# A change to a kernel

A Trainium2 kernel in raw Bass. Each change is traced through the code before it is run; then its result is given, and at the end why.

## The inputs

From the reference program:

~~~python
kernel_name = 'mk_conv_seq_d4_conv_nchw192_85d34d'
~~~

The reference program's inputs, by name, type and shape:

~~~text
x: float32 [4, 192, 56, 56]
L0_conv_bn_gamma: float32 [192]
L0_conv_bn_beta: float32 [192]
L0_conv_qkv_w: float32 [576, 192]
L0_conv_qkv_b: float32 [576]
L0_conv_dm_w: float32 [49, 64, 7, 7]
L0_conv_dm_b: float32 [49]
L0_conv_rel_bias: float32 [49, 6]
L0_conv_proj_w: float32 [192, 192]
L0_conv_proj_b: float32 [192]
L0_conv_c1_w: float32 [768, 192]
L0_conv_c1_b: float32 [768]
L0_conv_c2_w: float32 [192, 768]
L0_conv_c2_b: float32 [192]
L1_conv_wg1: float32 [32, 192]
L1_conv_bn2_g: float32 [32]
L1_conv_bn2_b: float32 [32]
L1_conv_bn2_m: float32 [32]
L1_conv_bn2_v: float32 [32]
L1_conv_wg2: float32 [32, 32]
L1_conv_bg2: float32 [32]
L1_conv_beta: float32 [1]
L1_conv_w1d: float32 [192, 192, 3]
L1_conv_b1d: float32 [192]
L1_conv_bn1_g: float32 [192]
L1_conv_bn1_b: float32 [192]
L1_conv_bn1_m: float32 [192]
L1_conv_bn1_v: float32 [192]
L2_conv_n1g: float32 [192]
L2_conv_n1b: float32 [192]
L2_conv_qkv_w: float32 [576, 192]
L2_conv_qkv_b: float32 [576]
L2_conv_temp: float32 [6, 1, 1]
L2_conv_rpb: float32 [225, 6]
L2_conv_proj_w: float32 [192, 192]
L2_conv_proj_b: float32 [192]
L2_conv_hft_w: float32 [192, 1, 3, 3]
L2_conv_hft_b: float32 [192]
L2_conv_n2g: float32 [192]
L2_conv_n2b: float32 [192]
L2_conv_fc1_w: float32 [768, 192]
L2_conv_fc1_b: float32 [768]
L2_conv_sgn_g: float32 [384]
L2_conv_sgn_b: float32 [384]
L2_conv_sg_w: float32 [384, 1, 3, 3]
L2_conv_sg_b: float32 [384]
L2_conv_fc2_w: float32 [192, 384]
L2_conv_fc2_b: float32 [192]
L3_conv_ln_w: float32 [192]
L3_conv_ln_b: float32 [192]
L3_conv_in_proj_w: float32 [384, 192]
L3_conv_conv_w: float32 [192, 1, 3, 3]
L3_conv_conv_b: float32 [192]
L3_conv_x_proj_w: float32 [4, 20, 192]
L3_conv_dt_proj_w: float32 [4, 192, 12]
L3_conv_dt_proj_b: float32 [4, 192]
L3_conv_A_log: float32 [4, 192, 4]
L3_conv_Ds: float32 [4, 192]
L3_conv_out_norm_w: float32 [192]
L3_conv_out_norm_b: float32 [192]
L3_conv_out_proj_w: float32 [192, 192]
~~~

## The kernel

This version passes the check below. Parts that the changes do not touch are left out, as marked.

~~~python
from contextlib import ExitStack, contextmanager
import concourse.bass as bass
from concourse import mybir
F32 = mybir.dt.float32
BF16 = mybir.dt.bfloat16
ALU = mybir.AluOpType
ACT = mybir.ActivationFunctionType
AX = mybir.AxisListType
B, C, H, W = 4, 192, 56, 56
N = H * W
G = 96
NCH = 7
CH = 8 * W
PW = 62
# ... lines 15 to 17 left out
PLACE = [0, 1, 2, 0, 1, 2, 3]
# ... lines 19 to 33 left out
def before(b, c, n, per=1):
# ... lines 35 to 51 left out
F = 4 * C
# ... lines 53 to 55 left out
NF = 32
ROUND = 1.5 * 2.0 ** 23
HEADS = 6
WS = 8
STEP = 6
NR = 10
SN = WS * PW
ON = STEP * PW
NP = NR // 2
HID = 4 * C
# ... lines 66 to 69 left out
SLAG = 5
KD, NST, RANK = 4, 4, 12
NBC = 2 * KD * NST
# ... lines 73 to 92 left out
def before(b, c, n, per=1):
# ... lines 94 to 99 left out
    def sem(name):
        held.append(nc.alloc_semaphore(name))
        return held[-1]
# ... lines 103 to 105 left out
def batchnorm_qkv(nc, x, gamma, beta, qkv_wT, qkv_b, qkvp):
    with ExitStack() as ctx:
        sb = lambda name, shape, dt=F32: ctx.enter_context(nc.sbuf_tensor(name, shape, dt))
        sem = ctx.enter_context(stage_semaphores(nc))
# ... lines 110 to 119 left out
        bias = sb("a_bias", [G, 6])
        zero = sb("a_zero", [G, B * 2, 3 * PW])
# ... lines 122 to 125 left out
        par_loaded = sem("a_par_loaded")
# ... lines 127 to 136 left out
        stored = [sem(f"a_stored{i}") for i in range(2)]
        block = ctx.enter_context(nc.Block())
        xv = x.rearrange("b (g p) h w -> b p g (h w)", g=2)
        qv = qkvp.rearrange("t (b g p) h w -> t b p g (h w)", b=B, g=2)
        @block.sync
        def _(sp):
# ... lines 143 to 150 left out
            for t in range(3):
                for r in (0, PW - 3):
                    dst = qkvp[t].rearrange("(n p) h w -> p n (h w)", p=G)[:, :, r * PW:(r + 3) * PW]
# ... lines 154 to 246 left out
def window_attention(nc, qkvp, dm_wT, dm_b, rel_bias, sel, ident, att):
    with ExitStack() as ctx:
        sb = lambda name, shape, dt=F32: ctx.enter_context(nc.sbuf_tensor(name, shape, dt))
        pt = lambda name, dt=F32, n=512: ctx.enter_context(nc.psum_tensor(name, [128, n], dt))
        sem = ctx.enter_context(stage_semaphores(nc))
# ... lines 252 to 278 left out
        cleared = sem("b_cleared")
# ... lines 280 to 303 left out
        stored = sem("b_stored")
# ... lines 305 to 307 left out
        av = att.rearrange("(u r) n -> u r n", r=128)
# ... lines 309 to 314 left out
        def _(sp):
            sp.wait_ge(cleared, 2)
# ... lines 317 to 326 left out
            def part(ua, uc):
# ... lines 328 to 330 left out
                for j in range(4):
                    if uc is not None:
# ... lines 333 to 336 left out
                        for t in range(2):
                            for s in range(2):
                                sp.dma_start(qk[o][64 * s + 32 * t:64 * s + 32 * t + 32, :, :].rearrange("p h w -> p (h w)"),
                                             qv[t, hidx, :, s * PW:(s + 61) * PW]).then_inc(qk_loaded[o], 16)
                    if ua is not None:
                        for c in ((), (0,), (1, 2), (3, 4, 5, 6))[j]:
                            sp.wait_ge(combined, NCH * ua + c + 1)
                            sp.dma_start(av[ua, :, c * CH:(c + 1) * CH], accg[:, c * CH:(c + 1) * CH]).then_inc(stored, 16)
            run(sp, part)
            sp.wait_ge(stored, 16 * NCH * NU)
# ... lines 347 to 406 left out
        def _(a):
            a.wait_ge(bias_ready, 1)
            def part(ua, uc):
# ... lines 410 to 413 left out
                for slot in range(SLOTS):
# ... lines 415 to 426 left out
                    if uc is not None and n < 16 and m == MB - 1:
# ... lines 428 to 431 left out
                        a.activation(lg[j % 2][0:113, 7 * cc:7 * cc + 7, :],
                                     pc[n % 2][0:113, 0:392].rearrange("p (a b) -> p a b", b=W), ACT.Identity,
                                     bias=curb[0:113, j:j + 1]).then_inc(conv_evac, 1)
                    if uc is not None and n >= 4:
# ... lines 436 to 442 left out
                        if stage in ("hi", "mid"):
                            part_i = 0 if stage == "hi" else 1
                            src = pr if stage == "hi" else res
                            a.wait_ge(prob_ready if stage == "hi" else rest_ready, hidx + 1)
# ... lines 447 to 449 left out
                            a.activation(px[:, :, 4, j, part_i, 0:9], src[:, :, 40:49], ACT.Copy)\
                                .then_inc(hi_ready if stage == "hi" else mid_ready, 1)
            run(a, part)
        @block.vector
        def _(v):
            v.memset(wdm[:, :, :, :], 0.0).then_inc(cleared, 1)
            v.memset(rel[:, :], 0.0)
            v.memset(dmb[:, :], 0.0).then_inc(cleared, 1)
            v.memset(px[:, :, :, :, :, :], 0.0).then_inc(cleared, 1)
            v.wait_ge(const_loaded, 16 * 20)
            v.wait_ge(cleared, 3)
# ... lines 461 to 464 left out
            def part(ua, uc):
                step = 0
                pend = None
                def flush():
                    nonlocal pend
                    if pend is not None:
# ... lines 471 to 473 left out
                        sl = accd[:, c * CH:(c + 1) * CH]
                        v.tensor_tensor(sl, sl, prodd[:, i % DR, :], ALU.add).then_inc(dadded, 1)
                        pend = None
                for slot in range(SLOTS):
                    n, m = divmod(slot, MB)
                    while ua is not None and step < NSTEP and AGG_SLOT[step] == slot:
# ... lines 480 to 483 left out
                        if k in G_TAPS:
                            i = G_TAPS.index(k)
                            if i == 0:
                                out = accg[:, c * CH:(c + 1) * CH]
                                if c == 0:
                                    v.wait_ge(stored, 16 * NCH * ua)
# ... lines 490 to 498 left out
                        dy, dx = divmod(k, 7)
                        v.tensor_tensor(out.rearrange("p (h w) -> p h w", w=W),
                                        pbc[step % 2][:, 0:CH].rearrange("p (h w) -> p h w", w=W),
                                        vv[:, 8 * c + dy:8 * c + dy + 8, dx:dx + W], ALU.mult).then_inc(weighted, 1)
# ... lines 503 to 508 left out
                    if uc is not None and n >= 4:
                        j = n // 4 - 1
                        hidx = 4 * uc + j
                        if n % 4 == 0 and m in (14, 16, 20, 24 if n < 16 else 23):
# ... lines 513 to 517 left out
                            v.tensor_reduce(mt.rearrange("p (t r) -> p t r", r=2), src, AX.X, ALU.max).then_inc(max_found, 1)
# ... lines 519 to 524 left out
                        stage = {(1, 2): "norm", (1, 10): "rest", (1, 18): "lo"}.get((n % 4, m)) if n < 16 else \
                            {25: "norm", 26: "rest", 27: "lo"}.get(m)
                        if stage == "norm":
                            v.wait_ge(exp_done, hidx + 1)
                            v.tensor_reduce(rs[:, :], pr[:, :, :], AX.X, ALU.add).then_inc(sum_step, 1)
# ... lines 530 to 539 left out
                        if stage == "lo":
# ... lines 541 to 544 left out
                            v.tensor_tensor(px[:, :, 4, j, 2, 0:9], res[:, :, 40:49], px[:, :, 4, j, 1, 0:9], ALU.subtract).then_inc(lo_ready, 1)
            run(v, part)
        @block.gpsimd
        def _(p):
            def part(ua, uc):
                if ua is None:
                    return
                for c in range(NCH):
                    sl = accg[:, c * CH:(c + 1) * CH]
                    for i in range(1, len(G_TAPS)):
                        k = G_TAPS[i]
                        e = c * 28 + i - 1
                        p.wait_ge(weighted, NSTEP * ua + c * TAPS + k + 1)
                        p.wait_ge(gadded, NGA * ua + e)
                        p.tensor_tensor(sl, sl, prodg[:, e % GR, :], ALU.add).then_inc(gadded, 1)
                    p.wait_ge(gadded, NGA * ua + (c + 1) * (len(G_TAPS) - 1))
                    p.wait_ge(dadded, NDA * ua + (c + 1) * (len(D_TAPS) - 1))
                    p.tensor_tensor(sl, sl, accd[:, c * CH:(c + 1) * CH], ALU.add).then_inc(combined, 1)
            run(p, part)
def selector():
    import numpy as np
    s = np.zeros((4, 3, K1, K1, 4, HD), mybir.dt.np(BF16))
    for j in range(4):
# ... lines 568 to 722 stand in the diff
        pt = lambda name: ctx.enter_context(nc.psum_tensor(name, [128, 512], F32))
        sem = ctx.enter_context(stage_semaphores(nc))
        xin = sb("g_xin", [G, 2, 56, PW])
        w1 = sb("g_w1", [G, 2, NF])
        w2 = sb("g_w2", [NF, NF])
        wo = sb("g_wo", [G, 2, C])
        p2 = sb("g_p2", [NF, 4])
        vb = sb("g_vb", [NF, 2])
        p1 = sb("g_p1", [G, 2, 5])
        bas = sb("g_bas", [NF, 49])
        ch = sb("g_ch", [G, 2])
        idf = sb("g_idf", [128, 128])
        xps = sb("g_xps", [G, B, 2, 49])
        s2 = sb("g_s2", [NF, 2])
        s1 = sb("g_s1", [G, 2, 2])
        act = [sb(f"g_act{i}", [NF, 8, PW]) for i in range(2)]
        gs = sb("g_gs", [NF, 7])
        gm = sb("g_gm", [NF, 4])
        diag = sb("g_diag", [NF, NF])
        ones = sb("g_ones", [NF, G])
        row = sb("g_row", [G, NF])
        tot = sb("g_tot", [G, 2])
        prm = sb("g_prm", [G, NF + 1])
# ... lines 746 to 755 left out
        pg = [pt(f"g_pg{i}") for i in range(2)]
        ps = pt("g_ps")
        pf = [pt(f"g_pf{i}") for i in range(2)]
# ... lines 759 to 769 left out
        diag_ready = sem("g_diag_ready")
# ... lines 771 to 777 left out
        stored = sem("g_stored")
        block = ctx.enter_context(nc.Block())
        @block.sync
        def _(sp):
            with nc.allow_non_contiguous_dma(reason="small vectors"):
                sp.dma_start(w1[:, :, :], wg1T.rearrange("(g p) o -> p g o", p=G)).then_inc(loaded, 16)
                sp.dma_start(w2[:, :], wg2T).then_inc(loaded, 16)
                sp.dma_start(wo[:, :, :], w1T.rearrange("(g p) o -> p g o", p=G)).then_inc(loaded, 16)
                for i in range(4):
                    sp.dma_start(p2[:, i:i + 1], bn2[i].rearrange("(k o) -> k o", o=1)).then_inc(loaded, 16)
                sp.dma_start(vb[:, 0:1], bg2.rearrange("(k o) -> k o", o=1)).then_inc(loaded, 16)
                sp.dma_start(vb[:, 1:2], beta.partition_broadcast(NF)).then_inc(loaded, 16)
                for i in range(5):
                    sp.dma_start(p1[:, :, i], bn1[i].rearrange("(g p) -> p g", p=G)).then_inc(loaded, 16)
# ... lines 792 to 794 left out
                sp.dma_start(xps[:, :, :, :].rearrange("p b g k -> p (b g) k"), xp.rearrange("(n p) k -> p n k", p=G)).then_inc(loaded, 16)
            sp.dma_start(xin[:, :, :, :].rearrange("p g h w -> p g (h w)"),
                         x1p.rearrange("(b g p) h w -> b p g (h w)", b=B, g=2)[0, :, :, 3 * PW:59 * PW]).then_inc(x_loaded, 16)
            sp.wait_ge(gate_ready, 1)
            sp.dma_start(gate, yo[:, :, :].rearrange("p g b -> p (g b)")).then_inc(stored, 16)
            sp.wait_ge(stored, 16)
        @block.tensor
        def _(pe):
# ... lines 803 to 812 left out
            pe.matmul(ps[0:NF, 0:1], w2[:, :], gm[:, 0:1], start=True, stop=True).then_inc(linear, 1)
            pe.wait_ge(diag_ready, 1)
# ... lines 815 to 830 left out
        def _(a):
            a.wait_ge(loaded, 16 * 18)
            a.activation(s2[:, 0:1], p2[:, 3:4], ACT.Sqrt, bias=EPS)
            a.activation(s1[:, :, 0], p1[:, :, 3], ACT.Sqrt, bias=EPS).then_inc(var_ready, 1)
            a.wait_ge(norm_ready, 1)
            for c in range(NCH):
# ... lines 837 to 839 left out
                a.activation(act[c % 2][:, :, :], pg[c % 2][0:NF, 0:8 * PW].rearrange("p (h w) -> p h w", w=PW), ACT.Relu,
                             bias=s2[:, 1:2], scale=s2[:, 0:1]).then_inc(activated, 1)
            a.wait_ge(linear, 1)
            a.activation(gm[:, 1:2], ps[0:NF, 0:1], ACT.Tanh, bias=vb[:, 0:1]).then_inc(tanh_done, 1)
        @block.vector
        def _(v):
# ... lines 846 to 859 left out
            v.tensor_tensor(s2[:, 1:2], p2[:, 1:2], s2[:, 1:2], ALU.subtract).then_inc(norm_ready, 1)
# ... lines 861 to 865 left out
            for c in range(NCH):
                v.wait_ge(activated, c + 1)
                v.tensor_reduce(gs[:, c:c + 1], act[c % 2][:, :, 3:3 + W], AX.XY, ALU.add).then_inc(mean_step, 1)
# ... lines 869 to 873 left out
            v.tensor_scalar(diag[:, :], idf[0:NF, 0:NF], gm[:, 2:3], None, ALU.mult).then_inc(diag_ready, 1)
# ... lines 875 to 915 left out
    return np.ascontiguousarray(np.arange(C, dtype=np.float32).reshape(2, G).T)
def window_strips(nc, x1p, gate, mask, n1g, n1b, qkv_wT, qkv_b, tempr, biasT, proj_wT, proj_b, ident, pout):
    with ExitStack() as ctx:
        sb = lambda name, shape, dt=F32: ctx.enter_context(nc.sbuf_tensor(name, shape, dt))
        pt = lambda name, p=128: ctx.enter_context(nc.psum_tensor(name, [p, 512], F32))
        sem = ctx.enter_context(stage_semaphores(nc))
# ... lines 922 to 927 left out
        wp = sb("d_wp", [G, 2, C])
        bp = sb("d_bp", [G, 2])
# ... lines 930 to 946 left out
        att = sb("d_att", [G, 2, ON])
# ... lines 948 to 951 left out
        par_loaded = sem("d_par_loaded")
        in_loaded = [sem(f"d_in_loaded{i}") for i in range(2)]
# ... lines 954 to 979 left out
        summed = sem("d_summed")
# ... lines 981 to 984 left out
        projected = sem("d_projected")
        p_evac = sem("d_p_evac")
        stored = [sem(f"d_stored{i}") for i in range(2)]
        block = ctx.enter_context(nc.Block())
        xv = x1p.rearrange("(b g p) h w -> b p g (h w)", b=B, g=2)
        ov = pout.rearrange("(b g p) h w -> b p g (h w)", b=B, g=2)
# ... lines 991 to 1054 left out
        def _(pe):
# ... lines 1056 to 1073 left out
            def qk(s, par, m):
# ... lines 1075 to 1079 left out
                for g in range(2):
                    kk = slice(0, G + g)
# ... lines 1082 to 1084 left out
            def score(s, i, par):
# ... lines 1086 to 1092 left out
                for h in range(HEADS):
                    kk = slice(0, G)
# ... lines 1095 to 1099 left out
            def values(s, i, par):
# ... lines 1101 to 1104 left out
                for k in range(2):
                    for odd in range(2):
                        for g in range(2):
                            kk = slice(0, G + g)
# ... lines 1109 to 1112 left out
            def turn(s, i, par):
# ... lines 1114 to 1132 left out
            def project(s):
                pe.wait_ge(divided, 3 * s + 3)
                for m in range(2):
                    pe.wait_ge(p_evac, 2 * s + m)
                    for g in range(2):
                        mm = pe.matmul(pP[0:G, 0:ON], wp[:, g, G * m:G * m + G], att[:, g, :], start=(g == 0), stop=(g == 1))
                    mm.then_inc(projected, 1)
# ... lines 1140 to 1173 left out
        def _(a):
# ... lines 1175 to 1187 left out
            def evac(s, par, m):
                a.wait_ge(qk_done, 4 * s + m + 1)
                if m < 2:
                    for j in range(3):
                        kk = slice(32 * j, 32 * j + 32)
# ... lines 1193 to 1197 left out
            def values(s, i, par):
                t = NP * s + i
                a.wait_ge(v_done, t + 1)
                for odd in range(2):
                    kk = slice(64 * odd, 64 * odd + 64)
# ... lines 1203 to 1210 left out
            def turn(s, i):
                a.wait_ge(turned, NP * s + i + 1)
                a.activation(et[:, :, :], pT[:, 0:384].rearrange("p (a n) -> p a n", a=3), ACT.Copy).then_inc(et_evac, 1)
            def finish(s, par, before):
                a.wait_ge(stored[par], 16 * before)
                for m in range(2):
                    a.wait_ge(projected, 2 * s + m + 1)
                    a.activation(out[par][:, m, :], pP[0:G, 0:ON], ACT.Identity, bias=bp[:, m:m + 1]).then_inc(p_evac, 1)
# ... lines 1219 to 1253 left out
        def _(v):
# ... lines 1255 to 1297 left out
            def lay(s, i, par):
# ... lines 1299 to 1302 left out
                for k in range(2):
                    dst = acc[par][:, :, :, STEP * (2 * i + k):STEP * (2 * i + k) + WS]
# ... lines 1305 to 1389 left out
def forward_block(nc, x1p, gate, pout, hft_w, hft_b, n2g, n2b, fc1_wT, fc1_b, sgn_g, sgn_b, sg_w, sg_b, fc2_wT, fc2_b, ident, x3):
    with ExitStack() as ctx:
        sb = lambda name, shape, dt=F32: ctx.enter_context(nc.sbuf_tensor(name, shape, dt))
        pt = lambda name, p=G: ctx.enter_context(nc.psum_tensor(name, [p, 512], F32))
        sem = ctx.enter_context(stage_semaphores(nc))
        w1 = sb("e_w1", [G, 2, HID])
        w2 = sb("e_w2", [G, 4, C])
# ... lines 1397 to 1413 left out
        xin = [sb(f"e_xin{i}", [G, 2, 8, PW]) for i in range(4)]
# ... lines 1415 to 1434 left out
        p1 = [pt(f"e_p1{i}") for i in range(2)]
        p2 = [pt(f"e_p2{i}") for i in range(2)]
        par_loaded = sem("e_par_loaded")
        in_loaded = [sem(f"e_in_loaded{i}") for i in range(4)]
        cleared = sem("e_cleared")
# ... lines 1440 to 1455 left out
        hidden = sem("e_hidden")
        gelu_done = sem("e_gelu_done")
# ... lines 1458 to 1468 left out
        mixed = sem("e_mixed")
        finished = sem("e_finished")
        stored = [sem(f"e_stored{i}") for i in range(2)]
        tick = sem("e_tick")
        block = ctx.enter_context(nc.Block())
        xv = x1p.rearrange("(b g p) h w -> b p g (h w)", b=B, g=2)
        pv = pout.rearrange("(b g p) h w -> b p g (h w)", b=B, g=2)
        ov = x3.rearrange("(b g p) n -> b p g n", b=B, g=2)
# ... lines 1477 to 1599 left out
            def expand(qm, m0):
                if m0 == 0:
                    pe.wait_ge(normed1, qm + 1)
                for m in range(m0, m0 + 4):
                    pe.wait_ge(gelu_done, 8 * qm + (m - 1 if m >= 2 else 0))
                    for g in range(2):
                        mm = pe.matmul(p1[m % 2][:, 0:CH], w1[:, g, G * m:G * m + G], xn[:, g, :], start=(g == 0), stop=(g == 1))
                    mm.then_inc(hidden, 1)
# ... lines 1608 to 1772 left out
def scan_inputs(nc, x3, ln_w, ln_b, in_wT, conv_w, conv_b, dts_wT, bc_wT, xc, zs, dts, bcs):
    with ExitStack() as ctx:
        sb = lambda name, shape, dt=F32: ctx.enter_context(nc.sbuf_tensor(name, shape, dt))
        pt = lambda name: ctx.enter_context(nc.psum_tensor(name, [G, 512], F32))
        sem = ctx.enter_context(stage_semaphores(nc))
        wo = sb("f_wo", [G, 2, 2 * C])
        w = sb("f_w", [G, 2, 2 * C])
        wd = sb("f_wd", [G, 2, KD * RANK])
# ... lines 1781 to 1788 left out
        xin = [sb(f"f_xin{i}", [G, 2, CH]) for i in range(4)]
# ... lines 1790 to 1798 left out
        hi = sb("f_hi", [G, CH], BF16)
# ... lines 1800 to 1804 left out
        par_loaded = sem("f_par_loaded")
# ... lines 1806 to 1808 left out
        in_loaded = [sem(f"f_in_loaded{i}") for i in range(4)]
# ... lines 1810 to 1816 left out
        projected = sem("f_projected")
# ... lines 1818 to 1837 left out
        def _(sp):
# ... lines 1839 to 1845 left out
            def step(b, k):
                now, expanded, finished = chunk(b, k, 0), chunk(b, k, 2), chunk(b, k, SLAG)
# ... lines 1848 to 1858 left out
                if finished:
                    b, c = finished
                    o = PLACE[c]
                    sl = slice(c * CH, (c + 1) * CH)
# ... lines 1863 to 1893 left out
        def _(pe):
# ... lines 1895 to 1905 left out
            def step(b, k):
# ... lines 1907 to 1925 left out
                if on1:
                    b1, c1 = on1
# ... lines 1928 to 1946 left out
        def _(a):
# ... lines 1948 to 1950 left out
            def step(b, k):
# ... lines 1952 to 1961 left out
                if on1:
                    b1, c1 = on1
# ... lines 1964 to 1995 left out
        def _(v):
# ... lines 1997 to 2004 left out
            def step(b, k):
# ... lines 2006 to 2011 left out
                def taps(first, last):
                    for t in range(first, last):
                        dy, dx = divmod(t, 3)
                        for g in range(2):
                            src = ct[PLACE[c3]][:, g, dy:dy + 8, dx:dx + W]
                            dst = img(cv[:, g, :])
# ... lines 2018 to 2055 left out
def scan_outputs(nc, x3, ys, zs, on_w, on_b, out_wT, out):
    with ExitStack() as ctx:
        sb = lambda name, shape, dt=F32: ctx.enter_context(nc.sbuf_tensor(name, shape, dt))
        pt = lambda name: ctx.enter_context(nc.psum_tensor(name, [G, 512], F32))
        sem = ctx.enter_context(stage_semaphores(nc))
# ... lines 2061 to 2066 left out
        xin = [sb(f"h_xin{i}", [G, 2, CH]) for i in range(NCH)]
# ... lines 2068 to 2075 left out
        par_loaded = sem("h_par_loaded")
# ... lines 2077 to 2088 left out
        projected = sem("h_projected")
        finished = sem("h_finished")
        stored = [sem(f"h_stored{i}") for i in range(4)]
# ... lines 2092 to 2097 left out
        def _(sp):
# ... lines 2099 to 2102 left out
            def step(b, k):
                if chunk(b, k, 0):
                    o = PLACE[k]
                    sl = slice(k * CH, (k + 1) * CH)
# ... lines 2107 to 2126 left out
        def _(pe):
            pe.wait_ge(par_loaded, 48)
            pe.wait_ge(consts, 1)
            def step(b, k):
                on1, on2, on3 = (chunk(b, k, lag) for lag in (1, 3, LAGS))
                if on1:
                    b1, c1 = on1
# ... lines 2134 to 2156 left out
        def _(a):
            a.wait_ge(par_loaded, 48)
            def step(b, k):
                on1, on2 = chunk(b, k, 1), chunk(b, k, 3)
                if on2:
                    b2, c2 = on2
# ... lines 2163 to 2167 left out
                if on1:
                    b1, c1 = on1
# ... lines 2170 to 2178 left out
        def _(v):
            v.memset(m192[:, :], 1.0 / C).then_inc(consts, 1)
            bc = lambda t: t.rearrange("p (o m) -> p o m", o=1).broadcast_to([G, 2, CH])
            def step(b, k):
# ... lines 2183 to 2188 left out
                if on1:
                    b1, c1 = on1
# ... lines 2191 to 2200 left out
                if on2:
                    b2, c2 = on2
# ... lines 2203 to 2206 left out
                if on3:
# ... lines 2208 to 2210 left out
                    for m in range(2):
                        v.wait_ge(projected, 2 * q3 + m + 1)
                        v.tensor_tensor(ot[o][:, m, :], pO[m][:, 0:CH], xin[c3][:, m, :], ALU.add).then_inc(finished, 1)
            pipeline(v, step, LAGS)
def scans(nc, xc, dts, bcs, dt_wT, dt_b, a_log, ds, sel, ys):
    with ExitStack() as ctx:
        sb = lambda name, shape, dt=F32: ctx.enter_context(nc.sbuf_tensor(name, shape, dt))
        pt = lambda name: ctx.enter_context(nc.psum_tensor(name, [128, 512], F32))
        sem = ctx.enter_context(stage_semaphores(nc))
        wd = sb("s_wd", [RANK, KD, C])
# ... lines 2221 to 2238 left out
        par_loaded = sem("s_par_loaded")
# ... lines 2240 to 2258 left out
        stored = [sem(f"s_stored{i}") for i in range(2)]
# ... lines 2260 to 2263 left out
        xv = xc.rearrange("(q u p) n -> q u p n", u=3, p=128)
# ... lines 2265 to 2276 left out
        def _(sp):
            with nc.allow_non_contiguous_dma(reason="small vectors, once"):
                sp.dma_start(wd[:, :, :], dt_wT.rearrange("k r d -> r k d")).then_inc(par_loaded, 16)
# ... lines 2280 to 2283 left out
            with sp.Fori(0, NP2) as q:
# ... lines 2285 to 2290 left out
                for u in range(3):
# ... lines 2292 to 2295 left out
                    sp.dma_start(xt[u][:, :], xv[q, u]).then_inc(x_loaded[u], 16)
# ... lines 2297 to 2303 left out
        def _(pe):
# ... lines 2305 to 2314 left out
            def rows(q, e, banks, used, done, bc):
# ... lines 2316 to 2318 left out
                for c in range(NCH):
# ... lines 2320 to 2325 left out
                    mm.then_inc(done, 1)
# ... lines 2327 to 2337 left out
        def _(a):
# ... lines 2339 to 2341 left out
            def begin(q, u):
                a.wait_ge(x_loaded[u], 16 * (q + 1))
                a.wait_ge(stored[u % 2], 16 * ((1 if u % 2 else 2) * q + u // 2))
                a.activation(yt[u % 2][:, :], xt[u][:, :], ACT.Copy, scale=dsum[:, u:u + 1]).then_inc(y_begun, 1)
            def softplus(q, s):
# ... lines 2347 to 2349 left out
                for c in range(NCH):
                    n = NCH * s + c
                    sl = slice(c * CH, (c + 1) * CH)
                    a.wait_ge(step_done, NSEC * NCH * q + n + 1)
                    a.activation(dt[o][:, sl], pD[n % 2][:, 0:CH], ACT.Relu, bias=db[:, u, k:k + 1])
                    a.activation(tmp[:, sl], pD[n % 2][:, 0:CH], ACT.Abs, bias=db[:, u, k:k + 1]).then_inc(step_evac, 1)
# ... lines 2356 to 2358 left out
                a.activation(tmp[:, :], tmp[:, :], ACT.Ln, bias=1.0).then_inc(log_taken, 1)
            def decay(q, e):
# ... lines 2361 to 2366 left out
                dst = da[e % 2][:, :]
                if k % 2:
                    src = src.rearrange("p (h w) -> p w h", w=W)
                    dst = dst.rearrange("p (w h) -> p w h", h=H)
                a.activation(dst, src, ACT.Exp, scale=al[:, u, NST * k + n:NST * k + n + 1]).then_inc(decay_ready, 1)
# ... lines 2372 to 2383 left out
        def _(v):
            v.wait_ge(par_loaded, 80)
            v.tensor_reduce(dsum[:, :], dsk[:, :, :], AX.X, ALU.add).then_inc(a_ready, 1)
            v.wait_ge(a_exp, 1)
            v.tensor_scalar(al[:, :, :], al[:, :, :], -1.0, None, ALU.mult).then_inc(a_ready, 1)
            with v.Fori(0, NP2) as q:
                for e in range(NIT):
                    s, n = divmod(e, NST)
# ... lines 2392 to 2410 left out
        def _(p):
# ... lines 2412 to 2419 left out
            with p.Fori(0, NP2) as q:
                step_size(q, 0)
                step_input(q, 0)
                for e in range(NIT):
                    s, n = divmod(e, NST)
                    u, k = divmod(s, KD)
# ... lines 2426 to 2437 left out
                    if k == KD - 1 and n == NST - 1:
                        p.wait_ge(y_added, NB * q + NCH * (e + 1))
                        p.sem_inc(tick, 1)
                        p.dma_start(yv[q, u], yt[u % 2][:, :]).then_inc(stored[u % 2], 16)
            p.wait_ge(stored[0], 16 * 2 * NP2)
            p.wait_ge(stored[1], 16 * NP2)
def bc_selector():
    import numpy as np
    return np.tile(np.eye(NBC, dtype=mybir.dt.np(BF16)), (3, 1))
def network(nc, a, s, out):
    batchnorm_qkv(nc, a["x"], a["bn_gamma"], a["bn_beta"], a["qkv1_wT"], a["qkv1_b"], s["qkvp"])
    window_attention(nc, s["qkvp"], a["dm_wT"], a["dm_b"], a["rel_bias"], a["tap_sel"], a["ident"], s["att"])
    mixer(nc, a["x"], s["att"], a["proj1_wT"], a["proj1_b"], a["c1_wT"], a["c1_b"], a["c2_wT"], a["c2_b"], s["x1p"], s["xp"])
    channel_gate(nc, s["x1p"], s["xp"], a["wg1T"], a["bn2"], a["wg2T"], a["bg2"], a["beta"], a["w1T"], a["bn1"],
                 a["basis"], a["chan"], a["ident"], s["gate"])
    window_strips(nc, s["x1p"], s["gate"], a["inside"], a["n1g"], a["n1b"], a["qkv2_wT"], a["qkv2_b"], a["tempr"],
                  a["biasT"], a["proj2_wT"], a["proj2_b"], a["ident"], s["pout"])
    forward_block(nc, s["x1p"], s["gate"], s["pout"], a["hft_w"], a["hft_b"], a["n2g"], a["n2b"], a["fc1_wT"], a["fc1_b"],
                  a["sgn_g"], a["sgn_b"], a["sg_w"], a["sg_b"], a["fc2_wT"], a["fc2_b"], a["ident"], s["x3"])
    scan_inputs(nc, s["x3"], a["ln_w"], a["ln_b"], a["in_wT"], a["conv_w"], a["conv_b"], a["dts_wT"], a["bc_wT"],
                s["xc"], s["zs"], s["dts"], s["bcs"])
    scans(nc, s["xc"], s["dts"], s["bcs"], a["dt_wT"], a["dt_b"], a["a_log"], a["ds"], a["bc_sel"], s["ys"])
    scan_outputs(nc, s["x3"], s["ys"], s["zs"], a["on_w"], a["on_b"], a["out_wT"], out)
def kernel(**inputs):
    import numpy as np
    import concourse.bacc as bacc
    from concourse.bass_utils import run_bass_kernel_spmd
    v = {name: np.asarray(value) for name, value in inputs.items()}
    l0 = {name[8:]: a for name, a in v.items() if name.startswith("L0_conv_")}
    l1 = {name[8:]: a for name, a in v.items() if name.startswith("L1_conv_")}
# ... lines 2468 to 2479 stand in the diff
        basis=dct_basis(), chan=channels(), ident=np.eye(128, dtype=np.float32), inside=inside(),
        n1g=l2["n1g"], n1b=l2["n1b"], qkv2_wT=l2["qkv_w"].T, qkv2_b=l2["qkv_b"],
        tempr=np.repeat(l2["temp"].reshape(HEADS), HD), biasT=relative(l2["rpb"]),
        proj2_wT=l2["proj_w"].T, proj2_b=l2["proj_b"],
        hft_w=l2["hft_w"].reshape(C, 9), hft_b=l2["hft_b"], n2g=l2["n2g"], n2b=l2["n2b"],
        fc1_wT=l2["fc1_w"].T, fc1_b=l2["fc1_b"], sgn_g=l2["sgn_g"], sgn_b=l2["sgn_b"],
        sg_w=l2["sg_w"].reshape(HID // 2, 9), sg_b=l2["sg_b"], fc2_wT=l2["fc2_w"].T, fc2_b=l2["fc2_b"],
        ln_w=l3["ln_w"], ln_b=l3["ln_b"], in_wT=l3["in_proj_w"].T, conv_w=l3["conv_w"].reshape(C, 9), conv_b=l3["conv_b"],
        dts_wT=l3["x_proj_w"][:, :RANK].reshape(KD * RANK, C).T, bc_wT=l3["x_proj_w"][:, RANK:].reshape(NBC, C).T,
        dt_wT=l3["dt_proj_w"].transpose(0, 2, 1), dt_b=two(l3["dt_proj_b"].T),
        a_log=two(l3["A_log"].transpose(1, 0, 2).reshape(C, KD * NST)), ds=two(l3["Ds"].T), bc_sel=bc_selector(),
        on_w=l3["out_norm_w"], on_b=l3["out_norm_b"], out_wT=l3["out_proj_w"].T,
    )
    between = dict(
        qkvp=((3, B * C, PW, PW), F32), att=((B * C, N), F32), x1p=((B * C, PW, PW), F32), xp=((B * C, DCT * DCT), F32),
        gate=((G, 2 * B), F32), pout=((B * C, NR * STEP, PW), F32), x3=((B * C, N), F32),
        xc=((B * C, N), F32), zs=((B * C, N), F32), dts=((B, KD * RANK, N), F32), bcs=((B, 3 * NBC, N), BF16),
        ys=((B * C, N), F32),
    )
    nc = bacc.Bacc("TRN2", target_bir_lowering=False, num_devices=1)
    arrays, args = {}, {}
    for name, a in laid.items():
        arrays[f"in_{name}"] = np.ascontiguousarray(a)
        args[name] = nc.dram_tensor(f"in_{name}", a.shape, mybir.dt.from_np(a.dtype), kind="ExternalInput").ap()
    scratch = {name: nc.dram_tensor(f"mid_{name}", shape, dt, kind="Internal").ap() for name, (shape, dt) in between.items()}
    out = nc.dram_tensor("out_y", (B, C, H, W), F32, kind="ExternalOutput").ap()
# ... lines 2506 to 2508 left out
~~~

## The check

Each version is built for the chip and then run in the instruction-level simulator with its race detector on. The run must end, and the outputs must be finite and agree with the reference within bounds. A version can fail by a data race, a semaphore race, a deadlock, NaN or inf, wrong values, a read of memory that it has not written, or a refusal by the build. The simulator fills memory that was never written with NaN and refuses most reads of bytes that still belong to an earlier tile.

## Change 1, to the kernel above

~~~diff
--- before.py
+++ after.py
@@ -568,155 +568,202 @@
         for k in range(K1):
             s[j, :, k, k, j, :] = 1
     return s.reshape(120, K1, 128)
+def paired(ap):
+    return ap.rearrange("(q t p) n -> q p t n", t=3, p=128)
 def mixer(nc, x, att, proj_wT, proj_b, c1_wT, c1_b, c2_wT, c2_b, x1p, xp):
     with ExitStack() as ctx:
         sb = lambda name, shape, dt=F32: ctx.enter_context(nc.sbuf_tensor(name, shape, dt))
-        pt = lambda name: ctx.enter_context(nc.psum_tensor(name, [G, 512], F32))
+        pt = lambda name: ctx.enter_context(nc.psum_tensor(name, [128, 512], F32))
         sem = ctx.enter_context(stage_semaphores(nc))
-        wp = sb("c_wp", [G, 2, C])
-        w1 = sb("c_w1", [G, 2, F])
-        w2 = sb("c_w2", [G, 8, C])
-        bp = sb("c_bp", [G, 2])
-        b1 = sb("c_b1", [G, 8])
-        b2 = sb("c_b2", [G, 2])
-        xin = [sb(f"c_xin{i}", [G, 2, CH]) for i in range(2)]
-        ain = [sb(f"c_ain{i}", [G, 2, CH]) for i in range(2)]
-        xa = [sb(f"c_xa{i}", [G, 2, CH]) for i in range(2)]
-        hid = [sb(f"c_hid{i}", [G, 8, CH]) for i in range(2)]
-        out = [sb(f"c_out{i}", [G, 2, 8, PW]) for i in range(2)]
-        pool_sum = sb("c_pool", [G, 2, 7, 7])
-        zero = sb("c_zero", [G, 8, 3 * PW])
-        pp = [pt(f"c_pp{i}") for i in range(2)]
-        p1 = [pt(f"c_p1{i}") for i in range(3)]
-        p2 = [pt(f"c_p2{i}") for i in range(2)]
+        wp = sb("c_wp", [128, 3, C])
+        wd = sb("c_wd", [128, 128])
+        w1 = sb("c_w1", [128, 3, F])
+        w2 = sb("c_w2", [128, 6, C])
+        bp = sb("c_bp", [128, 3])
+        b1 = sb("c_b1", [128, 6])
+        b2 = sb("c_b2", [128, 3])
+        xin = [sb(f"c_xin{i}", [128, 3, CH]) for i in range(2)]
+        ain = [sb(f"c_ain{i}", [128, 3, CH]) for i in range(2)]
+        xa = [sb(f"c_xa{i}", [128, 3, CH]) for i in range(2)]
+        hid = [sb(f"c_hid{i}", [128, 6, 2, CH]) for i in range(2)]
+        out = [sb(f"c_out{i}", [128, 3, 8, PW]) for i in range(2)]
+        pool_sum = sb("c_pool", [128, 3, 7, 7])
+        zero = sb("c_zero", [128, 6, 3 * PW])
+        ph = [pt(f"c_ph{i}") for i in range(4)]
+        po = [pt(f"c_po{i}") for i in range(4)]
         par_loaded = sem("c_par_loaded")
         in_loaded = [sem(f"c_in_loaded{i}") for i in range(2)]
         cleared = sem("c_cleared")
+        zeroed = sem("c_zeroed")
+        diag_cleared = sem("c_diag_cleared")
+        diag_ready = sem("c_diag_ready")
         border_stored = sem("c_border_stored")
-        projected = sem("c_projected")
-        added = sem("c_added")
         hidden = sem("c_hidden")
         gelu_done = sem("c_gelu_done")
-        mixed = sem("c_mixed")
-        finished = sem("c_finished")
+        summed = sem("c_summed")
+        taken = sem("c_taken")
         pooled = sem("c_pooled")
         stored = [sem(f"c_stored{i}") for i in range(2)]
         pool_stored = sem("c_pool_stored")
         block = ctx.enter_context(nc.Block())
-        xv = x.rearrange("b (g p) h w -> b p g (h w)", g=2)
-        av = att.rearrange("(b g p) n -> b p g n", b=B, g=2)
-        ov = x1p.rearrange("(b g p) h w -> b p g (h w)", b=B, g=2)
+        xv = paired(x.rearrange("b c h w -> (b c) (h w)"))
+        av = paired(att)
+        ov = x1p.rearrange("(q t p) h w -> q p t (h w)", t=3, p=128)
+        NS2 = 2 * NCH
+        turn = [("project", 0)]
+        for s in range(NS2):
+            turn += [("project", s + 1)] * (s + 1 < NS2) + [("mix", s)]
+        slot = {key: 3 * i for i, key in enumerate(turn)}
+        place = {"project": (0, 1, 2), "mix": (0, 2, 1)}
         @block.sync
         def _(sp):
-            sp.dma_start(wp[:, :, :], proj_wT.rearrange("(g p) o -> p g o", p=G)).then_inc(par_loaded, 16)
-            sp.dma_start(w1[:, :, :], c1_wT.rearrange("(g p) o -> p g o", p=G)).then_inc(par_loaded, 16)
-            sp.dma_start(w2[:, :, :], c2_wT.rearrange("(g p) o -> p g o", p=G)).then_inc(par_loaded, 16)
+            sp.dma_start(wp[:, :, :], proj_wT.rearrange("(t p) o -> p t o", p=128)).then_inc(par_loaded, 16)
+            sp.dma_start(w1[:, :, :], c1_wT.rearrange("(t p) o -> p t o", p=128)).then_inc(par_loaded, 16)
+            sp.dma_start(w2[:, :, :], c2_wT.rearrange("(t p) o -> p t o", p=128)).then_inc(par_loaded, 16)
             with nc.allow_non_contiguous_dma(reason="per-channel vectors"):
-                sp.dma_start(bp[:, :], proj_b.rearrange("(g p) -> p g", p=G)).then_inc(par_loaded, 16)
-                sp.dma_start(b1[:, :], c1_b.rearrange("(g p) -> p g", p=G)).then_inc(par_loaded, 16)
-                sp.dma_start(b2[:, :], c2_b.rearrange("(g p) -> p g", p=G)).then_inc(par_loaded, 16)
-            with sp.Fori(0, B) as b:
-                for c in range(NCH):
-                    o = c % 2
-                    sp.wait_ge(added, 2 * NCH * b + 2 * max(c - 1, 0))
-                    sl = slice(c * CH, (c + 1) * CH)
-                    sp.dma_start(ain[o][:, :, :], av[b, :, :, sl]).then_inc(in_loaded[o], 16)
-                    sp.dma_start(xin[o][:, :, :], xv[b, :, :, sl]).then_inc(in_loaded[o], 16)
+                sp.dma_start(bp[:, :], proj_b.rearrange("(t p) -> p t", p=128)).then_inc(par_loaded, 16)
+                sp.dma_start(b1[:, :], c1_b.rearrange("(t p) -> p t", p=128)).then_inc(par_loaded, 16)
+                sp.dma_start(b2[:, :], c2_b.rearrange("(t p) -> p t", p=128)).then_inc(par_loaded, 16)
+            for s in range(NS2):
+                q, c = divmod(s, NCH)
+                o = s % 2
+                if s >= 2:
+                    sp.wait_ge(taken, slot["project", s - 2] + 3)
+                sl = slice(c * CH, (c + 1) * CH)
+                sp.dma_start(ain[o][:, :, :], av[q, :, :, sl]).then_inc(in_loaded[o], 16)
+                sp.dma_start(xin[o][:, :, :], xv[q, :, :, sl]).then_inc(in_loaded[o], 16)
         @block.gpsimd
         def _(p):
-            p.memset(zero[:, :, :], 0.0).then_inc(cleared, 1)
+            p.memset(zero[:, :, :], 0.0).then_inc(zeroed, 1)
             p.memset(out[0][:, :, :, :], 0.0).then_inc(cleared, 1)
             p.memset(out[1][:, :, :, :], 0.0).then_inc(cleared, 1)
-            p.wait_ge(cleared, 1)
+            p.wait_ge(zeroed, 1)
             for r in (0, PW - 3):
-                dst = x1p.rearrange("(n p) h w -> p n (h w)", p=G)[:, :, r * PW:(r + 3) * PW]
+                dst = x1p.rearrange("(n p) h w -> p n (h w)", p=128)[:, :, r * PW:(r + 3) * PW]
                 p.dma_start(dst, zero[:, :, :]).then_inc(border_stored, 16)
-            with p.Fori(0, B) as b:
-                for c in range(NCH):
-                    o = c % 2
-                    p.wait_ge(finished, 2 * NCH * b + 2 * c + 2)
-                    p.dma_start(ov[b, :, :, (3 + 8 * c) * PW:(11 + 8 * c) * PW],
-                                out[o][:, :, :, :].rearrange("p g h w -> p g (h w)")).then_inc(stored[o], 16)
-                p.wait_ge(pooled, 2 * NCH * (b + 1))
-                p.dma_start(xp.rearrange("(b g p) k -> b p g k", b=B, g=2)[b],
-                            pool_sum[:, :, :, :].rearrange("p g a b -> p g (a b)")).then_inc(pool_stored, 16)
+            for s in range(NS2):
+                q, c = divmod(s, NCH)
+                o = s % 2
+                p.wait_ge(taken, slot["mix", s] + 3)
+                p.dma_start(ov[q, :, :, (3 + 8 * c) * PW:(11 + 8 * c) * PW],
+                            out[o][:, :, :, :].rearrange("p t h w -> p t (h w)")).then_inc(stored[o], 16)
+                if c == NCH - 1:
+                    p.wait_ge(pooled, 3 * NCH * (q + 1))
+                    p.dma_start(paired(xp)[q], pool_sum[:, :, :, :].rearrange("p t a b -> p t (a b)")).then_inc(pool_stored, 16)
             p.wait_ge(border_stored, 32)
-            p.wait_ge(stored[0], 16 * 4 * B)
-            p.wait_ge(stored[1], 16 * 3 * B)
-            p.wait_ge(pool_stored, 16 * B)
+            p.wait_ge(stored[0], 16 * NCH)
+            p.wait_ge(stored[1], 16 * NCH)
+            p.wait_ge(pool_stored, 32)
         @block.tensor
         def _(pe):
             pe.wait_ge(par_loaded, 96)
-            with pe.Fori(0, B) as b:
-                def project(c):
-                    o = c % 2
-                    pe.wait_ge(in_loaded[o], 32 * ((3 if o else 4) * b + c // 2 + 1))
-                    for m in range(2):
-                        pe.wait_ge(added, 2 * NCH * b + max(2 * (c - 1) + m + 1, 0))
-                        for g in range(2):
-                            mm = pe.matmul(pp[m][:, 0:CH], wp[:, g, m * G:(m + 1) * G], ain[o][:, g, :],
-                                           start=(g == 0), stop=(g == 1))
-                        mm.then_inc(projected, 1)
-                project(0)
-                for c in range(NCH):
-                    o = c % 2
-                    pe.wait_ge(added, 2 * NCH * b + 2 * c + 2)
-                    for m in range(8):
-                        pe.wait_ge(gelu_done, 8 * NCH * b + max(8 * c + m - 2, 0))
-                        for g in range(2):
-                            mm = pe.matmul(p1[(8 * c + m) % 3][:, 0:CH], w1[:, g, m * G:(m + 1) * G], xa[o][:, g, :],
-                                           start=(g == 0), stop=(g == 1))
-                        mm.then_inc(hidden, 1)
-                    if c + 1 < NCH:
-                        project(c + 1)
-                    for m in range(2):
-                        pe.wait_ge(finished, 2 * NCH * b + max(2 * (c - 1) + m + 1, 0))
-                        for k in range(8):
-                            if m == 0:
-                                pe.wait_ge(gelu_done, 8 * NCH * b + 8 * c + k + 1)
-                            mm = pe.matmul(p2[m][:, 0:CH], w2[:, k, m * G:(m + 1) * G], hid[o][:, k, :],
-                                           start=(k == 0), stop=(k == 7))
-                        mm.then_inc(mixed, 1)
+            pe.wait_ge(diag_ready, 2)
+            lo, hi = slice(0, 64), slice(64, 128)
+            def bank(key, t):
+                return po[(slot[key] + place[key[0]][t]) % 4]
+            def free(key, t):
+                k = slot[key] + place[key[0]][t] - 3
+                if k > 0:
+                    pe.wait_ge(taken, k)
+            def project(s):
+                key, o = ("project", s), s % 2
+                pe.wait_ge(in_loaded[o], 32 * (s // 2 + 1))
+                for t in range(3):
+                    free(key, t)
+                pe.matmul(bank(key, 0)[:, 0:CH], wp[:, 0, 0:128], ain[o][:, 0, :], start=True, stop=False)
+                pe.matmul(bank(key, 1)[:, 0:CH], wd[:, :], ain[o][:, 1, :], start=True, stop=False)
+                pe.matmul(bank(key, 2)[:, 0:CH], wp[:, 2, 64:192], ain[o][:, 2, :], start=True, stop=False)
+                pe.matmul(bank(key, 0)[:, 0:CH], wp[lo, 1, 0:128], ain[o][lo, 1, :], start=False, stop=True).then_inc(summed, 1)
+                pe.matmul(bank(key, 2)[:, 0:CH], wp[hi, 1, 64:192], ain[o][hi, 1, :], start=False, stop=True)
+                pe.matmul(bank(key, 1)[lo, 0:CH], wp[:, 0, 128:192], ain[o][:, 0, :], start=False, stop=True)
+                pe.matmul(bank(key, 1)[hi, 0:CH], wp[:, 2, 0:64], ain[o][:, 2, :], start=False, stop=True).then_inc(summed, 2)
+            def expand(s):
+                o = s % 2
+                pe.wait_ge(taken, slot["project", s] + 3)
+                for m0 in range(0, 6, 2):
+                    for m in range(m0, m0 + 2):
+                        for i, kk in ((0, lo), (1, hi)):
+                            k = 12 * s + 2 * m + i
+                            if k >= 4:
+                                pe.wait_ge(gelu_done, k - 3)
+                            pe.matmul(ph[k % 4][:, 0:CH], w1[kk, 1, 128 * m:128 * m + 128], xa[o][kk, 1, :], start=True, stop=False)
+                    for m in range(m0, m0 + 2):
+                        for i in range(2):
+                            k = 12 * s + 2 * m + i
+                            pe.matmul(ph[k % 4][:, 0:CH], w1[:, 2 * i, 128 * m:128 * m + 128], xa[o][:, 2 * i, :],
+                                      start=False, stop=True).then_inc(hidden, 1)
+            def mix(s):
+                key, o = ("mix", s), s % 2
+                free(key, 0)
+                for k in range(6):
+                    pe.wait_ge(gelu_done, 12 * s + 2 * k + 1)
+                    mm = pe.matmul(bank(key, 0)[:, 0:CH], w2[:, k, 0:128], hid[o][:, k, 0, :], start=(k == 0), stop=(k == 5))
+                mm.then_inc(summed, 1)
+                free(key, 2)
+                pe.wait_ge(gelu_done, 12 * s + 12)
+                for k in range(6):
+                    mm = pe.matmul(bank(key, 2)[:, 0:CH], w2[:, k, 64:192], hid[o][:, k, 1, :], start=(k == 0), stop=(k == 5))
+                mm.then_inc(summed, 1)
+                free(key, 1)
+                for k in range(6):
+                    pe.matmul(bank(key, 1)[lo, 0:CH], w2[:, k, 128:192], hid[o][:, k, 0, :], start=(k == 0), stop=(k == 5))
+                    mm = pe.matmul(bank(key, 1)[hi, 0:CH], w2[:, k, 0:64], hid[o][:, k, 1, :], start=(k == 0), stop=(k == 5))
+                mm.then_inc(summed, 1)
+            project(0)
+            for s in range(NS2):
+                expand(s)
+                if s + 1 < NS2:
+                    project(s + 1)
+                mix(s)
         @block.scalar
         def _(a):
-            with a.Fori(0, B) as b:
-                for c in range(NCH):
-                    o = c % 2
-                    a.wait_ge(mixed, 2 * NCH * b + 2 * max(c - 1, 0))
-                    for m in range(8):
-                        a.wait_ge(hidden, 8 * NCH * b + 8 * c + m + 1)
-                        a.activation(hid[o][:, m, :], p1[(8 * c + m) % 3][:, 0:CH], ACT.Gelu,
-                                     bias=b1[:, m:m + 1]).then_inc(gelu_done, 1)
+            a.wait_ge(par_loaded, 96)
+            for s in range(NS2):
+                o = s % 2
+                if s >= 2:
+                    a.wait_ge(summed, slot["mix", s - 2] + 3)
+                for m in range(6):
+                    for i in range(2):
+                        k = 12 * s + 2 * m + i
+                        a.wait_ge(hidden, k + 1)
+                        a.activation(hid[o][:, m, i, :], ph[k % 4][:, 0:CH], ACT.Gelu, bias=b1[:, m:m + 1]).then_inc(gelu_done, 1)
         @block.vector
         def _(v):
+            v.memset(wd[:, :], 0.0).then_inc(diag_cleared, 1)
             v.wait_ge(par_loaded, 96)
-            v.wait_ge(cleared, 3)
-            with v.Fori(0, B) as b:
-                def add(c):
-                    o = c % 2
-                    v.wait_ge(hidden, 8 * NCH * b + 8 * max(c - 1, 0))
-                    for m in range(2):
-                        v.wait_ge(projected, 2 * NCH * b + 2 * c + m + 1)
-                        v.scalar_tensor_tensor(xa[o][:, m, :], pp[m][:, 0:CH], bp[:, m:m + 1], xin[o][:, m, :],
-                                               ALU.add, ALU.add).then_inc(added, 1)
-                add(0)
-                for c in range(NCH):
-                    o = c % 2
-                    if c + 1 < NCH:
-                        add(c + 1)
-                    v.wait_ge(stored[o], 16 * ((3 if o else 4) * b + c // 2))
-                    if c == 0:
-                        v.wait_ge(pool_stored, 16 * b)
-                    for m in range(2):
-                        v.wait_ge(mixed, 2 * NCH * b + 2 * c + m + 1)
-                        v.scalar_tensor_tensor(out[o][:, m, :, 3:3 + W], p2[m][:, 0:CH].rearrange("p (h w) -> p h w", w=W),
-                                               b2[:, m:m + 1], xa[o][:, m, :].rearrange("p (h w) -> p h w", w=W),
-                                               ALU.add, ALU.add).then_inc(finished, 1)
-                    for m in range(2):
-                        v.wait_ge(finished, 2 * NCH * b + 2 * c + m + 1)
-                        v.tensor_reduce(pool_sum[:, m, c, :],
-                                        out[o][:, m, :, 3:3 + W].rearrange("p h (a w) -> p a h w", w=8),
-                                        AX.XY, ALU.add).then_inc(pooled, 1)
+            v.wait_ge(diag_cleared, 1)
+            v.wait_ge(cleared, 2)
+            v.tensor_copy(wd[0:64, 0:64], wp[0:64, 1, 128:192]).then_inc(diag_ready, 1)
+            v.tensor_copy(wd[64:128, 64:128], wp[64:128, 1, 0:64]).then_inc(diag_ready, 1)
+            def add(s):
+                o, k = s % 2, slot["project", s]
+                if s >= 2:
+                    v.wait_ge(hidden, 12 * (s - 1))
+                for t in range(3):
+                    v.wait_ge(summed, k + (1, 3, 3)[t])
+                    v.scalar_tensor_tensor(xa[o][:, t, :], po[(k + t) % 4][:, 0:CH], bp[:, t:t + 1], xin[o][:, t, :],
+                                           ALU.add, ALU.add).then_inc(taken, 1)
+            def finish(s):
+                q, c = divmod(s, NCH)
+                o, k = s % 2, slot["mix", s]
+                if s >= 2:
+                    v.wait_ge(stored[o], 16 * (s // 2))
+                if c == 0 and q:
+                    v.wait_ge(pool_stored, 16 * q)
+                for t in (0, 2, 1):
+                    v.wait_ge(summed, k + place["mix"][t] + 1)
+                    v.scalar_tensor_tensor(out[o][:, t, :, 3:3 + W], po[(k + place["mix"][t]) % 4][:, 0:CH].rearrange("p (h w) -> p h w", w=W),
+                                           b2[:, t:t + 1], xa[o][:, t, :].rearrange("p (h w) -> p h w", w=W),
+                                           ALU.add, ALU.add).then_inc(taken, 1)
+                v.wait_ge(taken, k + 3)
+                for t in range(3):
+                    v.tensor_reduce(pool_sum[:, t, c, :], out[o][:, t, :, 3:3 + W].rearrange("p h (a w) -> p a h w", w=8),
+                                    AX.XY, ALU.add).then_inc(pooled, 1)
+            add(0)
+            for s in range(NS2):
+                if s + 1 < NS2:
+                    add(s + 1)
+                finish(s)
 def channel_gate(nc, x1p, xp, wg1T, bn2, wg2T, bg2, beta, w1T, bn1, basis, chan, ident, gate):
     with ExitStack() as ctx:
         sb = lambda name, shape, dt=F32: ctx.enter_context(nc.sbuf_tensor(name, shape, dt))
@@ -2468,12 +2515,13 @@
     l2 = {name[8:]: a for name, a in v.items() if name.startswith("L2_conv_")}
     l3 = {name[8:]: a for name, a in v.items() if name.startswith("L3_conv_")}
     two = lambda a: np.tile(a, (2, 1))
+    twice = lambda a: np.tile(a, 2)
     laid = dict(
         x=v["x"],
         bn_gamma=l0["bn_gamma"], bn_beta=l0["bn_beta"], qkv1_wT=l0["qkv_w"].T, qkv1_b=l0["qkv_b"],
         dm_wT=l0["dm_w"].transpose(1, 2, 3, 0), dm_b=l0["dm_b"], rel_bias=l0["rel_bias"], tap_sel=selector(),
-        proj1_wT=l0["proj_w"].T, proj1_b=l0["proj_b"], c1_wT=l0["c1_w"].T, c1_b=l0["c1_b"],
-        c2_wT=l0["c2_w"].T, c2_b=l0["c2_b"],
+        proj1_wT=two(l0["proj_w"].T), proj1_b=twice(l0["proj_b"]), c1_wT=two(l0["c1_w"].T), c1_b=l0["c1_b"],
+        c2_wT=l0["c2_w"].T, c2_b=twice(l0["c2_b"]),
         wg1T=l1["wg1"].T, bn2=np.stack([l1["bn2_g"], l1["bn2_b"], l1["bn2_m"], l1["bn2_v"]]), wg2T=l1["wg2"].T,
         bg2=l1["bg2"], beta=l1["beta"], w1T=l1["w1d"][:, :, 1].T,
         bn1=np.stack([l1["bn1_g"], l1["bn1_b"], l1["bn1_m"], l1["bn1_v"], l1["b1d"]]),
~~~

### Trace

1. Hunks in order.
- `paired` is a new helper: "(q t p) n -> q p t n", with t=3 and p=128.
- `mixer` tiles go from G=96 to 128 partitions. New are `wd` and the banks `ph[0..3]` and `po[0..3]`. `pp/p1/p2` are gone.
- Semaphores: `projected/added/mixed/finished` become `summed/taken`; `zeroed/diag_cleared/diag_ready` are added.
- `slot`, `place` and `turn` define an order of PSUM uses.
- SP, GpSimd, PE, ScalarE and VectorE bodies are unrolled over NS2=14 strips, two images each.
- Host side: `two(proj_w.T)`, `two(c1_w.T)`, `twice` of proj_b and c2_b.

2. Shapes and space. B*C=768=2*3*128, so q is 0..1. `two(proj_w.T)` is [384,192], which fills `wp[128,3,192]`. `two(c1_w.T)` is [384,768] for `w1`. c2_w.T is [768,192] for `w2[128,6,192]`, c1_b is 768=6*128, and `twice` gives 384=3*128. SBUF per partition is about 109 KB, of which `hid` is 43008 bytes. PSUM is 4+4 banks of 2 KiB, exactly the 8 there are; earlier stages release theirs by their ExitStack.

3. Do the weights match the channels? Tile 0 is image A channels 0..127. Tile 1 is A 128..191 in partitions 0..63 and B 0..63 in 64..127. Tile 2 is B 64..191.
- Output tile 0: `wp[:, 0, 0:128]` on `ain` tile 0, plus `wp[lo, 1, 0:128]` on lo of tile 1. All 192 inputs of A are covered.
- Output tile 2: `wp[:, 2, 64:192]` plus `wp[hi, 1, 64:192]`, all of B.
- Output tile 1: `wd` holds `wp[0:64, 1, 128:192]` and `wp[64:128, 1, 0:64]` block-diagonally, then lo gains `wp[:, 0, 128:192]` and hi gains `wp[:, 2, 0:64]`. Complete.
- `expand`, i=0: `w1[lo,1]` and `w1[:,0]`; i=1: `w1[hi,1]` and `w1[:,2]`. Complete.
- `mix`: columns 0:128, 64:192, 128:192 and 0:64 with hid index 0, 1, 0, 1. Correct.

4. Accumulation bits. In `project` bank 1 is opened by a 128-partition start=True, then lo and hi add with start=False. Bits are set in all four quadrants, so both add. In `mix` bank 1 has two interleaved groups, each with its own start=True. Would one clear the other? The Trainium skill's PSUM page says a first matmul clears the bank only on the 32-partition quadrants written; lo is quadrants 0-1 and hi is 2-3, so they stay independent.

5. Row tiles. The K=64 matmuls on lo and hi rows could run together. In `expand` lo goes to bank k%4 with k even and hi to the next bank, so no two row tiles share a bank. In `project` the fourth matmul writes bank 0 and the fifth bank 2. The lo/hi outputs of bank 1 are column tiles with full rows, on disjoint partitions, which that page allows. Operand start partitions are 0 and 64: legal.

6. The `po` order. turn = project0, project1, mix0, project2, mix1, ..., project13, mix12, mix13, with slots 0, 3, 6, 9, 12, ... PE calls project(0), then expand(s), project(s+1), mix(s). VectorE calls add(0), then add(s+1), finish(s). The two orders agree. `taken` is raised in index order: add with t=0,1,2 and finish with t=0,2,1, whose places are 0,1,2. Index j uses bank j%4, last held by j-4, free at taken >= j-3, which is `slot + place - 3`.
- project1: indices 3,4,5 wait 0 (skipped), 1, 2.
- mix0: 6,7,8 wait 3, 4, 5.
- project2: 9,10,11 wait 6, 7, 8, supplied by add(1) and two of finish(0).
- mix13, slot 81: waits 78, 79, 80. Supply is add(13) at slot 75 and finish(12) at 78, giving up to 81, and neither needs mix13.

7. `summed`. project raises 1 when bank 0 ends and 2 when bank 1 ends; tile 2 ended earlier on PE. Could tile 2 be unfinished at k+3? The tensor engine page says MATMULs start and complete in program order, so the increment on the seventh covers the fifth. add waits k+1, k+3, k+3. mix raises three times in order t=0,2,1, and finish waits k+1, k+2, k+3. The increment of 2 is an unusual amount on a compute instruction; the skill's overview gives 1 as the compute step. The wait k+3 follows from 1+2. The only residue is whether the builder accepts 2.

8. `ph` and gelu. k=12s+2m+i; start waits gelu_done k-3, meaning gelus 0..k-4 ended, the last user of bank k%4. A group of four needs only the previous four, whose `hidden` is already raised: no cycle. ScalarE waits hidden k+1. It waits `summed >= slot["mix", s-2] + 3` before rewriting `hid[o]`, so mix(s-2) has read it. mix tile 0 waits 12s+2k+1, exactly hid[k,0]; tile 2 waits 12s+12.

9. `xa`, `xin`, `ain`. add(s) waits hidden 12(s-1), so expand(s-2) is over; finish(s-2) read `xa[o]` on VectorE, and `v.wait_ge(taken, k + 3)` inside it confirms completion. finish(s) reads `xa` after `summed` of mix(s), which follows expand(s), which waited taken slot+3. SP reloads at s>=2 after add(s-2), itself after project(s-2) read `ain`. `in_loaded[o]` gets 32 per strip, and the next 32 cannot start before PE met the earlier wait. VectorE reads `xin` only after `summed`, behind PE's `in_loaded` wait.

10. `wd` and `out`. memset, `diag_cleared` 1, `par_loaded` 96, then two copies and `diag_ready` 2 on which PE waits. `out` memsets raise `cleared` to 2, awaited before any finish. `zero` has its own `zeroed`, awaited before the border DMAs. `zero` [128,6,186] fits the destination; rows 0..2 and 59..61 are disjoint from strips 3..58.

11. Stores and pool. finish(s) for s>=2 waits `stored[o]` 16*(s//2): s=2 waits 16, s=13 waits 96, raised by s=1,3,...,11. The final totals are 7 stores per parity, 112. At s=7 VectorE waits pool_stored 16; GpSimd issues that DMA after pooled 21, raised by finish(6), so nothing circles. Final 32 is met. Do the pool reductions of strip s read `out[o]` before finish(s+2) writes it? VectorE is FIFO and a later op does not start until the earlier pipe drains, with finish(s+1)'s self-wait on `taken` between: the reads come first.

12. Removed waits: the old per-image `added`, `finished` and `mixed` waits are replaced as in steps 6 to 11. The riskiest access is bank 1 shared by lo and hi, closed by the quadrant rule, followed by bank reuse, closed by `pe.wait_ge(taken, k)`. No fault was found; a refusal of the increment by 2 is the remaining doubt. The forecast is a pass.

Verdict before the run: it passes the check (chance of passing: 87 in 100).

### Result

The version passed the check. It also gave the right result on a Trainium2 chip.

## Why change 1 passed

A near version failed with a semaphore race:

~~~text
SemaphoreRace: Pool (I-11400) waits for semaphore $103 c_cleared >= 1, which can be met by Pool (I-11396) (incremented it to 1) and also by Pool (I-11396) (incremented it to 1), Pool (I-11397) (incremented it to 2), Pool (I-11398) (incremented it to 4): on hardware the wait may pass after either.
~~~

From that version to this one (the hunks that bear on the fault; 4 others are left out):

~~~diff
--- before.py
+++ after.py
@@ -595,4 +595,6 @@
         in_loaded = [sem(f"c_in_loaded{i}") for i in range(2)]
         cleared = sem("c_cleared")
+        zeroed = sem("c_zeroed")
+        diag_cleared = sem("c_diag_cleared")
         diag_ready = sem("c_diag_ready")
         border_stored = sem("c_border_stored")
@@ -632,8 +635,8 @@
         @block.gpsimd
         def _(p):
-            p.memset(zero[:, :, :], 0.0).then_inc(cleared, 1)
+            p.memset(zero[:, :, :], 0.0).then_inc(zeroed, 1)
             p.memset(out[0][:, :, :, :], 0.0).then_inc(cleared, 1)
             p.memset(out[1][:, :, :, :], 0.0).then_inc(cleared, 1)
-            p.wait_ge(cleared, 1)
+            p.wait_ge(zeroed, 1)
             for r in (0, PW - 3):
                 dst = x1p.rearrange("(n p) h w -> p n (h w)", p=128)[:, :, r * PW:(r + 3) * PW]
@@ -727,11 +730,10 @@
         @block.vector
         def _(v):
-            v.memset(wd[:, :], 0.0).then_inc(cleared, 1)
+            v.memset(wd[:, :], 0.0).then_inc(diag_cleared, 1)
             v.wait_ge(par_loaded, 96)
-            v.wait_ge(cleared, 4)
+            v.wait_ge(diag_cleared, 1)
+            v.wait_ge(cleared, 2)
             v.tensor_copy(wd[0:64, 0:64], wp[0:64, 1, 128:192]).then_inc(diag_ready, 1)
             v.tensor_copy(wd[64:128, 64:128], wp[64:128, 1, 0:64]).then_inc(diag_ready, 1)
-            done = {"project": (1, 3, 3), "mix": (1, 3, 2)}
-            order = {"project": (0, 1, 2), "mix": (0, 2, 1)}
             def add(s):
                 o, k = s % 2, slot["project", s]
~~~

The border DMAs read `zero`, so their wait must prove the memset of `zero` finished. That is the place that could most easily break. `p.memset(zero[:, :, :], 0.0).then_inc(zeroed, 1)` followed by `p.wait_ge(zeroed, 1)` keeps it right: `zeroed` has one increment and the wait needs it.

In the near version four instructions raised `cleared`: three GpSimd memsets and VectorE's `v.memset(wd[:, :], 0.0)`. The wait was for 1, so either the memset of `zero`, the first of the three on GpSimd, or the `wd` memset, which nothing orders with GpSimd, could meet it. The message fits this: Pool I-11396, I-11397 and I-11398 raised it to 1, 2 and 4, so the step to 3 was likely the VectorE memset, which the message does not name. Had that come first, the DMA could have read `zero` before it was written (not run).

The rule behind the message: a wait is a race when an increment that it did not count could also meet it in place of one that it counted, and is ordered neither after the wait nor after the increments that it counted. In the passing version `diag_cleared` has one increment with a wait for 1, and `cleared` has two with a wait for 2, so each wait needs every increment.

The trace in hindsight. The forecast was right. Step 10 decided it, with "`zero` has its own `zeroed`" and the counts 1 for `diag_cleared` and 2 for `cleared`, though it did not say why sharing would fail. Step 12 ranked bank 1 first instead.

Step 11 is false in "a later op does not start until the earlier pipe drains": the Trainium skill's VectorE page adds that a next op that is not held starts earlier. What stands is finish(s+1)'s wait on `taken` at k+3, raised by ops queued behind the reductions.

The result settles step 7's doubt: the increment by 2 was accepted in the simulator and the chip run came out right, although the skill's overview says compute semaphores step by 1.

To carry over. When a memset on another engine is added to a semaphore that several memsets already raise, check that every wait on it needs all its increments, or that each increment it does not count is ordered after the wait or after the increments it counts; otherwise a semaphore of its own for the wait, as here, is one cure.
